# Last-group unit order: dense experts interleaved after every third slot, row transposes issued earlier and moved to another PSUM bank in the tail, index waits split

A Trainium2 kernel in raw Bass, reviewed for correctness before it was run.

## The reference

~~~python
import numpy as np
import jax
import jax.numpy as jnp
def _softmax(x, axis=-1):
    return jax.nn.softmax(x, axis=axis)
def _gelu(x):
    return jax.nn.gelu(x, approximate=True)
def _silu(x):
    return jax.nn.silu(x)
def _sigmoid(x):
    return jax.nn.sigmoid(x)
def _layernorm(x, axis=-1, eps=1e-05):
    m = jnp.mean(x, axis=axis, keepdims=True)
    v = jnp.var(x, axis=axis, keepdims=True)
    return (x - m) / jnp.sqrt(v + eps)
def _scatter_add(tgt, idx, src, axis=0):
    return tgt.at[idx].add(src)
def _segment_sum(src, seg, n):
    return jax.ops.segment_sum(src, seg, n)
kernel_name = 'mk_adaln_d1_jaxref_r8_7c14a1'
def setup_inputs(seed: int=0):
    np.random.seed(seed)
    _w = jnp.asarray
    def _L0_attn_setup():
        import jax, jax.numpy as jnp
        import numpy as np
        DIM, SSM, RNN = (128, 64, 128)
        key = jax.random.key(seed)
        ks = jax.random.split(key, 16)
        s = 0.02
        B, N = (8, 256)
        return {'x': jax.random.normal(ks[0], (B, N, DIM), jnp.float32), 'A': jax.random.normal(ks[1], (SSM, SSM), jnp.float32) * s, 'Bw': jax.random.normal(ks[2], (SSM, DIM), jnp.float32) * s, 'Bb': jnp.zeros((SSM,), jnp.float32), 'Cw': jax.random.normal(ks[3], (DIM, SSM), jnp.float32) * s, 'Cb': jnp.zeros((DIM,), jnp.float32), 'Dw': jax.random.normal(ks[4], (DIM, DIM), jnp.float32) * s, 'Db': jnp.zeros((DIM,), jnp.float32), 'W_ih': jax.random.normal(ks[5], (3 * RNN, DIM), jnp.float32) * s, 'b_ih': jnp.zeros((3 * RNN,), jnp.float32), 'W_hh': jax.random.normal(ks[6], (3 * RNN, RNN), jnp.float32) * s, 'b_hh': jnp.zeros((3 * RNN,), jnp.float32), 'proj_w': jax.random.normal(ks[7], (DIM, RNN), jnp.float32) * s, 'proj_b': jnp.zeros((DIM,), jnp.float32), 'gate_w': jax.random.normal(ks[8], (2, DIM), jnp.float32) * s, 'gate_b': jnp.zeros((2,), jnp.float32)}
    _L0_attn_in = _L0_attn_setup()
    def _L0_ffn_setup():
        import jax, jax.numpy as jnp
        import numpy as np
        B, S, H, E, DFF = (4, 512, 128, 8, 512)
        key = jax.random.key(seed)
        k0, k1, k2, k3 = jax.random.split(key, 4)
        hidden_states = jax.random.normal(k0, (B, S, H), dtype=jnp.float32)
        gate_w = jax.random.normal(k1, (E, H), dtype=jnp.float32) * 0.02
        w1 = jax.random.normal(k2, (E, H, DFF), dtype=jnp.float32) * 0.02
        b1 = jnp.zeros((E, DFF), dtype=jnp.float32)
        w2 = jax.random.normal(k3, (E, DFF, H), dtype=jnp.float32) * 0.02
        b2 = jnp.zeros((E, H), dtype=jnp.float32)
        return {'hidden_states': hidden_states, 'gate_w': gate_w, 'w1': w1, 'b1': b1, 'w2': w2, 'b2': b2}
    _L0_ffn_in = _L0_ffn_setup()
    _L0_c = _w((lambda *s: np.random.randn(*s).astype(np.float32) * 0.05)(8, 128))
    _L0_wmod = _w((lambda *s: np.random.randn(*s).astype(np.float32) * 0.05)(128, 6 * 128) * 128 ** (-0.5))
    _d = {'L0_attn_x': _L0_attn_in['x'], 'L0_attn_A': _L0_attn_in['A'], 'L0_attn_Bw': _L0_attn_in['Bw'], 'L0_attn_Bb': _L0_attn_in['Bb'], 'L0_attn_Cw': _L0_attn_in['Cw'], 'L0_attn_Cb': _L0_attn_in['Cb'], 'L0_attn_Dw': _L0_attn_in['Dw'], 'L0_attn_Db': _L0_attn_in['Db'], 'L0_attn_W_ih': _L0_attn_in['W_ih'], 'L0_attn_b_ih': _L0_attn_in['b_ih'], 'L0_attn_W_hh': _L0_attn_in['W_hh'], 'L0_attn_b_hh': _L0_attn_in['b_hh'], 'L0_attn_proj_w': _L0_attn_in['proj_w'], 'L0_attn_proj_b': _L0_attn_in['proj_b'], 'L0_attn_gate_w': _L0_attn_in['gate_w'], 'L0_attn_gate_b': _L0_attn_in['gate_b'], 'L0_ffn_gate_w': _L0_ffn_in['gate_w'], 'L0_ffn_w1': _L0_ffn_in['w1'], 'L0_ffn_b1': _L0_ffn_in['b1'], 'L0_ffn_w2': _L0_ffn_in['w2'], 'L0_ffn_b2': _L0_ffn_in['b2'], 'L0_c': _L0_c, 'L0_wmod': _L0_wmod}
    _x0 = _d['L0_attn_x']
    _d['L0_attn_x'] = jax.random.normal(jax.random.fold_in(jax.random.key(seed), 1), (8, 512, 128), dtype=_x0.dtype)
    del _x0
    return _d
def reference(L0_attn_x, L0_attn_A, L0_attn_Bw, L0_attn_Bb, L0_attn_Cw, L0_attn_Cb, L0_attn_Dw, L0_attn_Db, L0_attn_W_ih, L0_attn_b_ih, L0_attn_W_hh, L0_attn_b_hh, L0_attn_proj_w, L0_attn_proj_b, L0_attn_gate_w, L0_attn_gate_b, L0_ffn_gate_w, L0_ffn_w1, L0_ffn_b1, L0_ffn_w2, L0_ffn_b2, L0_c, L0_wmod):
    def _L0_attn_ref(x, A, Bw, Bb, Cw, Cb, Dw, Db, W_ih, b_ih, W_hh, b_hh, proj_w, proj_b, gate_w, gate_b):
        import jax, jax.numpy as jnp
        import numpy as np
        DIM, SSM, RNN = (128, 64, 128)
        B, N, D = x.shape
        R = W_hh.shape[1]
        bx = jnp.einsum('bnd,sd->bns', x, Bw) + Bb
        dx = jnp.einsum('bnd,ed->bne', x, Dw) + Db
        gx = jax.nn.sigmoid(jnp.einsum('bnd,gd->bng', x, gate_w) + gate_b)
        ih = jnp.einsum('bnd,rd->bnr', x, W_ih) + b_ih
        bx_t = jnp.swapaxes(bx, 0, 1)
        dx_t = jnp.swapaxes(dx, 0, 1)
        gx_t = jnp.swapaxes(gx, 0, 1)
        ih_t = jnp.swapaxes(ih, 0, 1)
        h_ssm0 = jnp.zeros((B, A.shape[0]), x.dtype)
        h_rnn0 = jnp.zeros((B, R), x.dtype)
        def step(carry, inp):
            h_ssm, h_rnn = carry
            bxt, dxt, gxt, iht = inp
            h_ssm = jax.nn.silu(h_ssm @ A.T + bxt)
            y_ssm = h_ssm @ Cw.T + Cb + dxt
            hh = h_rnn @ W_hh.T + b_hh
            i_r, i_z, i_n = jnp.split(iht, 3, axis=-1)
            h_r, h_z, h_n = jnp.split(hh, 3, axis=-1)
            r = jax.nn.sigmoid(i_r + h_r)
            z = jax.nn.sigmoid(i_z + h_z)
            n = jnp.tanh(i_n + r * h_n)
            h_rnn = (1.0 - z) * n + z * h_rnn
            y_rnn = h_rnn @ proj_w.T + proj_b
            fused = gxt[:, :1] * y_ssm + gxt[:, 1:2] * y_rnn
            return ((h_ssm, h_rnn), fused)
        _, out = jax.lax.scan(step, (h_ssm0, h_rnn0), (bx_t, dx_t, gx_t, ih_t))
        return jnp.swapaxes(out, 0, 1)
    def _L0_ffn_ref(hidden_states, gate_w, w1, b1, w2, b2):
        import jax, jax.numpy as jnp
        import numpy as np
        B, S, H, E, DFF = (4, 512, 128, 8, 512)
        b, s, h = hidden_states.shape
        x = hidden_states.reshape(-1, h)
        gate_logits = x @ gate_w.T
        gate_probs = jax.nn.softmax(gate_logits, axis=-1)
        expert_idx = jnp.argmax(gate_probs, axis=-1)
        expert_w = jnp.take_along_axis(gate_probs, expert_idx[:, None], axis=1)[:, 0]
        out = jnp.zeros_like(x)
        n_experts = w1.shape[0]
        for e in range(n_experts):
            ye = jax.nn.relu(x @ w1[e] + b1[e]) @ w2[e] + b2[e]
            sel = (expert_idx == e)[:, None]
            out = out + jnp.where(sel, ye * expert_w[:, None], 0.0)
        return out.reshape(b, s, h)
    x = L0_attn_x
    mod = (_silu(L0_c) @ L0_wmod).reshape(L0_c.shape[0], 6, 1, -1)
    sa, ca, ga, sb, cb, gb = (mod[:, 0], mod[:, 1], mod[:, 2], mod[:, 3], mod[:, 4], mod[:, 5])
    ga = (2 * (ga >= 0) - 1) * jnp.maximum(jnp.abs(ga), 0.25)
    gb = (2 * (gb >= 0) - 1) * jnp.maximum(jnp.abs(gb), 0.25)
    h = _layernorm(x, axis=-1) * (1 + ca) + sa
    x = x + ga * _L0_attn_ref(h, L0_attn_A, L0_attn_Bw, L0_attn_Bb, L0_attn_Cw, L0_attn_Cb, L0_attn_Dw, L0_attn_Db, L0_attn_W_ih, L0_attn_b_ih, L0_attn_W_hh, L0_attn_b_hh, L0_attn_proj_w, L0_attn_proj_b, L0_attn_gate_w, L0_attn_gate_b)
    h = _layernorm(x, axis=-1) * (1 + cb) + sb
    x = x + gb * _L0_ffn_ref(h, L0_ffn_gate_w, L0_ffn_w1, L0_ffn_b1, L0_ffn_w2, L0_ffn_b2)
    return x
_drawn_inputs = setup_inputs
def setup_inputs(seed=0):
    import zlib
    import numpy as np
    out = dict(_drawn_inputs(seed))
    spreads = {'L0_attn_Bb': (0.0, 0.8),
     'L0_attn_Cb': (0.0, 0.571),
     'L0_attn_Db': (0.0, 0.614),
     'L0_attn_b_ih': (0.0, 0.8),
     'L0_attn_b_hh': (0.0, 0.8),
     'L0_attn_proj_b': (0.0, 0.582),
     'L0_attn_gate_b': (0.0, 0.8),
     'L0_ffn_b1': (0.0, 0.8),
     'L0_ffn_b2': (0.0, 0.8)}
    factors = {'L0_attn_A': 8.0,
     'L0_attn_Bw': 8.0,
     'L0_attn_Cw': 8.0,
     'L0_attn_W_ih': 8.0,
     'L0_attn_W_hh': 8.0,
     'L0_attn_proj_w': 8.0,
     'L0_attn_gate_w': 8.0,
     'L0_ffn_gate_w': 8.0,
     'L0_ffn_w1': 8.0,
     'L0_ffn_w2': 8.0}
    for name, (base, spread) in spreads.items():
        noise = np.random.default_rng([zlib.crc32(name.encode()), seed]).standard_normal(out[name].shape)
        drawn = base * np.exp(spread * noise) if base else spread * noise
        out[name] = jnp.asarray(drawn.astype(out[name].dtype))
    for name, factor in factors.items():
        out[name] = (out[name] * factor).astype(out[name].dtype)
    return out
~~~

## The kernel before

This version passed the check below.

Parts that the change does not touch are left out, as marked.

~~~python
import concourse.bass as bass
from concourse import mybir
from contextlib import ExitStack
F32 = mybir.dt.float32
BF16 = mybir.dt.bfloat16
I32 = mybir.dt.int32
U32 = mybir.dt.uint32
ALU = mybir.AluOpType
ACT = mybir.ActivationFunctionType
AX = mybir.AxisListType
P = 128
B = 8
T = 16
NT = 32
SSM = 64
E = 8
FC = 4
EPS = 1e-5
BANK = 512
R_WIDE, N_WIDE, Z_WIDE, S_WIDE = 16, 32, 32, 128
HW = 32
KB = 3
W_HH, W_IH, W_B, W_DG = 0, 3 * P, 6 * P, 7 * P
W_PROJ = W_DG + P + 2
W_ROUTE = W_PROJ + P
W_MOD = W_ROUTE + E
W_ALL = W_MOD + 6 * P
BI_ALL = 2 * P + 2
CB_N, CB_IH, CB_HH = 0, 2, 5
CB_ALL = 8
C_ID, C_SCORE = 0, P
C_ALL = C_SCORE + E
Y_S, Y_G, Y_R = 0, P, P + 2
SEED_STEPS = 6
BIAS_STEPS = 9
SIZE = [6, 7, 7, 6, 5]
NG = len(SIZE)
FIRST = [sum(SIZE[:k]) for k in range(NG)]
GMAX = max(SIZE)
SMAX = GMAX + E - 1
SLOT0 = [sum(SIZE[:k]) + k * (E - 1) for k in range(NG + 1)]
NSLOT = SLOT0[NG]
ORDER = [("slot", n) for n in range(SLOT0[NG - 1])]
for i in range(SIZE[-1] + E - 1):
    ORDER.append(("slot", SLOT0[NG - 1] + i))
    if i % 4 == 3 and i // 4 < 2:
        ORDER.append(("expert", i // 4))
ORDER += [("expert", e) for e in range(sum(what == "expert" for what, _ in ORDER), E)]
SLOT_OF = {i: n for i, (what, n) in enumerate(ORDER) if what == "slot"}
EXPERT_OF = {i: n for i, (what, n) in enumerate(ORDER) if what == "expert"}
DISPATCH_STEPS = 10
PLACE_STEPS = 5
INDEX_STEPS = 6
BLOCKS = -(-(E * GMAX + E - 1) // FC) * FC
NBUF = 7
ND = 4
RING = 12
W_EXP = 2 * FC * P + FC + P
ENDED = (2, 2, 0, 0, 0, 0, 0, 0, 0, 1, 1, 0, 0, 0, 1, 0)
NEXT = (0, 0, 0, 0, 0, 0, 0, 1, 1, 0, 0, 1, 1, 1, 0, 0)
ROOM = 2
def taken(u):
    return (ENDED[u % T] if u >= T else 0) + (NEXT[u % T] if u < (NT - 1) * T else 0)
def group_of_tile(j):
    return max(k for k in range(NG) if FIRST[k] <= j)
def group_of_slot(n):
    return max(k for k in range(NG) if SLOT0[k] <= n)
def last_tile(k):
    return FIRST[k] + SIZE[k] - 1
NS = FIRST[-1] + SIZE[-1]
def place_at(j, n):
    if n < 2:
        return (j + 2) * T - 1
    return (j + 2) * T + (n - 2 if j + 2 < NT else 0)
def dispatch_at(k, n):
    at = (last_tile(k) + 2) * T
    return at + (2 + n if at < NT * T else 1 + n // 3)
def scatter_at(j):
    return (j + 2) * T + (4 if j + 2 < NT else 0)
def rows_at(k):
    return dispatch_at(k, DISPATCH_STEPS - 1) + 1
def schedule():
    at, u, used = {}, 0, 0
    def room(u):
        if u >= NT * T:
            return 3 if u < NT * T + T else 2
        return ROOM - taken(u)
    for k in range(NG):
        first, end = SLOT0[k], SLOT0[k + 1] if k < NG - 1 else len(ORDER)
        todo = [("X", first, 0)]
        for n in range(first, end):
            todo += [("A", n, 0), ("A", n, 1)]
            if n > first:
                todo += [("B", n - 1, 0), ("B", n - 1, 1)]
            todo += [("C", n, 0), ("C", n, 1)]
            if n + 1 < end and n + 1 in SLOT_OF:
                todo += [("X", n + 1, 0)]
            todo += [("D", n, 0), ("D", n, 1)]
        todo += [("B", end - 1, 0), ("B", end - 1, 1)]
        if rows_at(k) + 4 > u:
            u, used = rows_at(k) + 4, 0
        for i, what in enumerate(todo):
            if i == 1:
                u, used = u + 1, 0
            while used >= room(u):
                u, used = u + 1, 0
            at.setdefault(u, []).append(what)
            used += 1
    return at
UNITS = schedule()
Y_STEP = {SLOT_OF[i]: u for u, what in UNITS.items() for kind, i, second in what
          if kind == "B" and second and i in SLOT_OF}
Y_AT = {u: n for n, u in Y_STEP.items()}
def final_steps():
    gather, final, u, f = {}, {}, 0, 0
    for k in range(NG):
        done = Y_STEP[SLOT0[k + 1] - 1]
        for i in range(SIZE[k]):
            u = max(u + 1, done + 4)
            if u < NT * T:
                u += (9 - u) % (T if k < 2 else T // 2)
            if u >= NT * T:
                u = max(u, gather[FIRST[k] + i - 1] + (9 if k < NG - 1 else 3), NT * T + 13)
            gather[FIRST[k] + i] = u
            f = max(f + 1, u + (6 if u < NT * T else 12))
            final[FIRST[k] + i] = f
    return gather, final
GATHER_AT, FINAL_AT = final_steps()
TAIL = NT * T + 1
X_STEP = {SLOT_OF[i]: u for u, what in UNITS.items() for kind, i, second in what if kind == "X"}
U_END = max(max(FINAL_AT.values()), max(UNITS)) + 4
def adaln_kernel(nc, x, silu_in, weights, ssm_weights, w1, b1, w2, b2, col_bias, bias_a, bias_b,
                 bias_const, const, out):
    ctx = ExitStack()
    with ctx:
        def sb(name, shape, dt=F32):
            return ctx.enter_context(nc.sbuf_tensor(name, shape, dt))
        def bank(name):
            return ctx.enter_context(nc.psum_tensor(name, [P, 512], F32))
        def sem(name):
            return ctx.enter_context(nc.semaphore(name))
        x_sb = sb("x_sb", [P, NT * P])
        w_sb = sb("w_sb", [P, W_ALL])
        ws_sb = sb("ws_sb", [P, 2 * P])
        w_all = sb("w_all", [P, E, W_EXP])
        wx = sb("wx", [P, NBUF, W_EXP])
        wx1, wx2 = wx[:, :, 0:FC * P], wx[:, :, FC * P:2 * FC * P]
        bx1, bx2 = wx[:, :, 2 * FC * P:2 * FC * P + FC], wx[:, :, 2 * FC * P + FC:W_EXP]
        cb_sb = sb("cb_sb", [P, CB_ALL])
        gate_bias = sb("gate_bias", [P, 3])
        r_seed = sb("r_seed", [P, P])
        n_seed = sb("n_seed", [P, 2 * P])
        z_seed, s_seed = sb("z_seed", [P, P]), sb("s_seed", [P, P])
        const_sb = sb("const_sb", [P, C_ALL])
        ba_sb = sb("ba_sb", [KB, BI_ALL])
        bb_sb = sb("bb_sb", [KB, BI_ALL])
        bc_sb = sb("bc_sb", [KB, KB])
        part_f = sb("part_f", [KB, BI_ALL])
        part_b = sb("part_b", [KB, BI_ALL], BF16)
# ... lines 160 to 224 left out
        block_f = sb("block_f", [P, SMAX])
        expert = sb("expert", [P, NG, SMAX], I32)
        place = sb("place", [P, NG, SMAX], I32)
        index_f = sb("index_f", [P, 1])
        x_index = sb("x_index", [P, SMAX], U32)
# ... lines 230 to 233 left out
        y_index = sb("y_index", [P, SIZE[-1]], U32)
        xs_sb = sb("xs_sb", [P, NBUF, P])
        xT = sb("xT", [P, 2, P])
        hid_a = sb("hid_a", [P, 2, P])
        hid_b = sb("hid_b", [P, 2, P])
# ... lines 239 to 244 left out
        nr_bank = [bank("nr_bank0"), bank("nr_bank1")]
        z_bank, s_bank = bank("z_bank"), bank("s_bank")
        hid_bank = [bank("hid_bank_a"), bank("hid_bank_b")]
        y_bank = bank("y_bank")
        work = bank("work")
        rows = [nc.dram_tensor(f"rows{g}", (BLOCKS * P, P), F32) for g in range(3)]
        y_rows = nc.dram_tensor("y_rows", ((SIZE[-1] + E - 1) * P, P), F32)
# ... lines 252 to 263 left out
        r_seeded, n_seeded, z_seeded, s_seeded, seed_step = (
            sem("r_seeded"), sem("n_seeded"), sem("z_seeded"), sem("s_seeded"), sem("seed_step"))
        pre_n_ready, hs_ready, tanh_ready, h_ready = (
            sem("pre_n_ready"), sem("hs_ready"), sem("tanh_ready"), sem("h_ready"))
        ve1_done, ve2_done, rs1_ready, rs2_ready = sem("ve1_done"), sem("ve2_done"), sem("rs1_ready"), sem("rs2_ready")
        ln1_step, h1_ready = sem("ln1_step"), sem("h1_ready")
# ... lines 270 to 283 left out
        yg_loaded = [sem(f"yg_loaded{b}") for b in range(4)]
        x_filled, xT_ready = sem("x_filled"), sem("xT_ready")
        index_step = sem("index_step")
        last_loaded = [sem(f"last_loaded{b}") for b in range(NBUF)]
        w1a_ready, w1b_ready, relu_a_ready, relu_b_ready = (
            sem("w1a_ready"), sem("w1b_ready"), sem("relu_a_ready"), sem("relu_b_ready"))
        gate_ready, acc_step = sem("gate_ready"), sem("acc_step")
        w2_done, y_ready, fin_step, o_ready, stored = (
            sem("w2_done"), sem("y_ready"), sem("fin_step"), sem("o_ready"),
            [sem("stored0"), sem("stored1")])
        def ge(eng, s, n):
            if n > 0:
                eng.wait_ge(s, n)
        def exists(tile):
            return 0 <= tile < NT
        def steps(step):
            for u in range(U_END):
                step(u, u // T, u // T % 2, u % T)
        def below(n, b, m):
            return len(range(b, n, m)) if n > b else 0
        def r_cols(q, t, width=B):
            return nr_bank[1 - q][:, 2 * P + t * B:2 * P + t * B + width]
        def n_pairs(q, t, width=B):
            return nr_bank[q][:, 2 * t * B:2 * (t * B + width)].rearrange("p (b k) -> p b k", k=2)
        def h_of(q, t, width=B):
            return h_ring[:, q, t, 0:3 * width].rearrange("p (b m) -> p b m", m=3)[:, :, 2]
        def scan_data(pq, pt):
            return h_ring[:, pq, pt, 1:1 + 3 * B]
        def blocks(k):
            return rows[k % 3].ap().rearrange("(s p) d -> p s d", p=P)
        def bias1(i, chunk):
            if i in EXPERT_OF:
                return w_all[:, EXPERT_OF[i], 2 * FC * P + chunk:2 * FC * P + chunk + 1]
            return bx1[:, SLOT_OF[i] % NBUF, chunk:chunk + 1]
        def dense_y(e):
            return (nr_bank[0], nr_bank[1], z_bank, s_bank)[e % ND][:, 0:P]
        def z_cols(g, width=B):
            at = g % (2 * T) * B
            return z_bank[:, at:at + width]
        def s_cols(g, rows=P, width=B):
            at = g % (2 * T) * B
            return s_bank[0:rows, at:at + width]
        mod_sa, mod_ca, mod_ga, mod_sb, mod_cb, mod_gb = (mod[:, k * P:(k + 1) * P] for k in range(6))
        ident = const_sb[:, C_ID:C_ID + P]
        ones_tok = ones_bf[0:KB, :]
        block = ctx.enter_context(nc.Block())
        @block.sync
        def _(eng):
            eng.dma_start(ct_sb[:, :], silu_in[:, :]).then_inc(c_loaded, 16)
            eng.dma_start(x_sb[:, 0:2 * P], x[:, 0:2 * P]).then_inc(x0_loaded, 16)
            eng.dma_start(cb_sb[:, :], col_bias[:, :]).then_inc(s_loaded, 16)
            eng.dma_start(const_sb[:, :], const[:, :]).then_inc(s_loaded, 16)
            eng.dma_start(w_sb[:, 0:W_MOD], weights[:, 0:W_MOD]).then_inc(w_loaded, 16)
            eng.wait_ge(ws_cleared, 1)
            eng.dma_start(ws_sb[0:SSM, 0:SSM], ssm_weights[:, 0:SSM]).then_inc(w_loaded, 16)
            eng.dma_start(ws_sb[0:SSM, P:2 * P], ssm_weights[:, SSM:SSM + P]).then_inc(w_loaded, 16)
            eng.dma_start(ba_sb[:, :], bias_a[:, :]).then_inc(bias_loaded, 16)
            eng.dma_start(bb_sb[:, :], bias_b[:, :]).then_inc(bias_loaded, 16)
            eng.dma_start(bc_sb[:, :], bias_const[:, :]).then_inc(bias_loaded, 16)
            eng.dma_start(x_sb[:, 2 * P:], x[:, 2 * P:]).then_inc(x_loaded, 16)
# ... lines 344 to 353 left out
            def load_expert(n):
# ... lines 355 to 358 left out
                if n == 0:
                    eng.wait_ge(w_all_loaded, 64)
                e = eng.value_load(expert[0:1, k, s:s + 1], min_val=0, max_val=E - 1)
                eng.dma_start(wx[:, b:b + 1, :], w_all[:, bass.ds(e, 1), :]).then_inc(wx_loaded[b], 16)
                if k == NG - 1:
                    return
                if s == 0:
                    eng.wait_ge(scattered[k % 3], 16 * sum(SIZE[i] for i in range(k % 3, k + 1, 3)))
                at = block_of[n] = eng.value_load(place[0:1, k, s:s + 1], min_val=0, max_val=BLOCKS - 1)
                eng.dma_start(xs_sb[:, b:b + 1, :], blocks(k)[:, bass.ds(at, 1), :]).then_inc(xs_loaded[b], 16)
            def store_y(n):
                k, b = group_of_slot(n), n % NBUF
                ge(eng, y_ready, n + 1)
                if k == NG - 1:
                    s = n - SLOT0[k]
                    eng.dma_start(y_rows.ap()[s * P:(s + 1) * P, :], y_sb[:, b, :]).then_inc(y_stored[b], 16)
# ... lines 375 to 378 left out
            for n in range(NSLOT):
                k = group_of_slot(n)
                at = rows_at(k)
                if n >= NBUF:
                    at = max(at, Y_STEP[n - NBUF] + 1)
                load_at.setdefault(at, []).append(n)
            def step(u, c, q, t):
                if t == 0 and c in (2, 6):
                    ge(eng, h_ready, u)
                    zero_rows(1 if c == 2 else 2)
                if u - 1 in Y_AT:
                    store_y(Y_AT[u - 1])
                for n in load_at.get(u, []):
                    load_expert(n)
                for j in range(NS):
                    if u == FINAL_AT[j] + 3 and FINAL_AT[j] < TAIL:
                        ge(eng, o_ready, j + 1)
                        eng.dma_start(out[:, j * P:(j + 1) * P], o_sb[:, j % 2, :]).then_inc(stored[j % 2], 16)
# ... lines 397 to 400 left out
        def _(eng):
# ... lines 402 to 409 left out
            eng.memset(s_ring[:, 0, :, :], 0.0).then_inc(state_zeroed, 1)
            nc.gpsimd.iota(order_i[:, :], [[1, P]], base=0, channel_multiplier=-1).then_inc(iota_set, 1)
            nc.gpsimd.iota(count_i[:, :], [[1, 16]], base=0, channel_multiplier=0).then_inc(iota_set, 1)
            nc.gpsimd.iota(block_i[:, :], [[P, E * GMAX]], base=0, channel_multiplier=0).then_inc(iota_set, 1)
            eng.wait_ge(zeros_set, 3)
            def rstd(j, mv, ve, rs, step, ve_done, ready):
                ge(eng, step, 3 * j + 2)
                ge(eng, ready, j)
                nc.gpsimd.tensor_tensor(ve[:, :], mv[:, 1:2], eps[:, :], ALU.add).then_inc(ve_done, 1)
                ge(eng, ve_done, j + 1)
                nc.gpsimd.tensor_tensor(rs[:, :], ve[:, :], half[:, :], ALU.pow).then_inc(ready, 1)
            def index(tensor, j):
                return bass.IndirectOffsetOnAxis(ap=tensor[:, j:j + 1], axis=0)
            def scatter(j):
                k = group_of_tile(j)
                if j == FIRST[k]:
                    eng.wait_ge(rows_zeroed[k % 3], 16)
                    if k >= 3:
                        for b in range(4):
                            ge(eng, yg_loaded[b], 16 * below(FIRST[k - 2], b, 4))
                eng.wait_ge(placed, PLACE_STEPS * (j + 1))
                nc.gpsimd.indirect_dma_start(rows[k % 3].ap(), index(pos, j),
                                             h2_ring[:, j % RING, :], None).then_inc(scattered[k % 3], 16)
            def gather(j):
                k = group_of_tile(j)
                for b in range(NBUF):
                    ge(eng, y_stored[b], 16 * below(SLOT0[k + 1], b, NBUF))
                ge(eng, o_ready, j - 3)
                if k == NG - 1:
                    nc.gpsimd.indirect_dma_start(yg[:, j % 4, :], None, y_rows.ap(),
                                                 index(y_index, j - FIRST[k])).then_inc(yg_loaded[j % 4], 16)
                    return
                nc.gpsimd.indirect_dma_start(yg[:, j % 4, :], None,
                                             rows[k % 3].ap(), index(pos, j)).then_inc(yg_loaded[j % 4], 16)
            def load_rows(n):
                k, b = NG - 1, n % NBUF
                s = n - SLOT0[k]
                ge(eng, x_filled, n - NBUF + 1)
                if s == 0:
                    eng.wait_ge(index_step, INDEX_STEPS)
                    eng.wait_ge(scattered[k % 3], 16 * sum(SIZE[i] for i in range(k % 3, k + 1, 3)))
                nc.gpsimd.indirect_dma_start(xs_sb[:, b, :], None, rows[k % 3].ap(),
                                             index(x_index, s)).then_inc(last_loaded[b], 16)
            rstd(0, mv1, ve1, rs1, ln1_step, ve1_done, rs1_ready)
            def step(u, c, q, t):
                if t == 1 and exists(c + 1):
                    rstd(c + 1, mv1, ve1, rs1, ln1_step, ve1_done, rs1_ready)
                if t == 6 and exists(c - 1):
                    rstd(c - 1, mv2, ve2, rs2, ln2_step, ve2_done, rs2_ready)
                for n in range(SLOT0[NG - 1], NSLOT):
                    if u == max(rows_at(NG - 1) + 1, X_STEP[n] - 12):
                        load_rows(n)
                for j in range(NS):
                    if u == scatter_at(j):
                        ge(eng, h_ready, min(u, NT * T))
                        scatter(j)
                    if u == GATHER_AT[j]:
                        ge(eng, h_ready, min(u, NT * T))
                        gather(j)
            steps(step)
        @block.scalar
        def _(eng):
            eng.dma_start(w_sb[:, W_MOD:], weights[:, W_MOD:]).then_inc(m_loaded, 16)
            eng.wait_ge(zeros_set, 1)
            def clear(ring, first, end, width):
                nc.scalar.copy(ring[:, 1, first:end, :], zeros[:, 0:width].unsqueeze(1).to_broadcast(
                    [P, end - first, width])).then_inc(ring_cleared, 1)
            clear(h_ring, 0, 8, 3 * HW)
            eng.wait_ge(c_loaded, 16)
            nc.scalar.activation(ct_sig[:, :], ct_sb[:, :], ACT.Sigmoid).then_inc(ct_sig_done, 1)
            clear(h_ring, 8, T - 1, 3 * HW)
            clear(s_ring, 0, 8, S_WIDE)
            eng.wait_ge(mod_filled, 2)
            nc.scalar.copy(mod[:, 3 * P:6 * P], nr_bank[1][:, 0:3 * P]).then_inc(mod_copied, 1)
            def pre_transposed(j, q):
                ge(eng, h1T_filled, j + 1)
                nc.scalar.copy(h1T[:, q, :], work[:, 0:P]).then_inc(h1T_ready, 1)
            def seed_r(q):
                nc.scalar.copy(r_cols(q, 0, P), r_seed[:, :]).then_inc(r_seeded, 1)
            def seed_z(q):
                nc.scalar.copy(z_bank[:, q * P:(q + 1) * P], z_seed[:, :]).then_inc(z_seeded, 1)
            def seed_s(q):
                nc.scalar.copy(s_bank[:, q * P:(q + 1) * P], s_seed[:, :]).then_inc(s_seeded, 1)
            def exponentials(j):
                ge(eng, ld_ready, j + 1)
                ge(eng, onehot_ready, j)
                nc.scalar.activation(sp[:, :], ld[:, :], ACT.Sigmoid).then_inc(sp_ready, 1)
                nc.scalar.activation(sn[:, :], ld[:, :], ACT.Sigmoid, scale=-1.0).then_inc(sp_ready, 1)
            def seed_n_part(q, part):
                half = slice(part * P, (part + 1) * P)
                nc.scalar.copy(nr_bank[q][:, half], n_seed[:, half]).then_inc(n_seeded, 1)
            def leave_psum(kind, i):
                if kind == "X":
                    n = SLOT_OF[i]
                    ge(eng, x_filled, n + 1)
                    nc.scalar.copy(xT[:, n % 2, :], hid_bank[0][:, P:2 * P]).then_inc(xT_ready, 1)
                else:
                    h = kind == "C"
                    ge(eng, w1a_ready, 2 * i + h + 1)
                    nc.scalar.activation(hid_a[:, h, :], hid_bank[0][:, 0:P], ACT.Relu,
                                         bias=bias1(i, 2 * h)).then_inc(relu_a_ready, 1)
            def step(g, c, q, t):
                pq, pt = (q, t - 1) if t else (1 - q, T - 1)
                if exists(c):
                    ge(eng, r_ready, g + 1)
                    nc.scalar.activation(r_fac[:, t % 2, :, 1], r_cols(q, t),
                                         ACT.Sigmoid).then_inc(rn_ready, 1)
                if 0 < g <= NT * T:
                    ge(eng, s_ready, g)
                    if t == 5 and exists(c + 1):
                        seed_s(1 - q)
                    nc.scalar.activation(s_fac[0:SSM, :], s_cols(g - 1, SSM), ACT.Sigmoid).then_inc(s_fac_ready, 1)
                late = [(kind, n) for place, (kind, n, second) in enumerate(UNITS.get(g - 1, []))
                        if place > 0 and not second and kind in "XAC"]
                full = exists(c) and t in (2, 5, 12)
                for kind, n in late:
                    if kind == "C" or not full:
                        leave_psum(kind, n)
                j = c - 1
                if exists(j):
                    if t == 2:
                        ge(eng, y_filled, j + 1)
                        nc.scalar.activation(g_sb[:, :], work[:, Y_G:Y_G + 2], ACT.Sigmoid).then_inc(gates_ready, 1)
                    if t == 12:
                        exponentials(j)
# ... lines 535 to 553 left out
                if exists(j):
                    if t == 0:
                        ge(eng, h_ready, c * T)
                        nc.scalar.copy(h_hist[:, :].rearrange("p (t b) -> p t b", b=B),
                                       h_ring[:, 1 - q, :, 0:3 * B].rearrange("p t (b m) -> p t b m", m=3)[:, :, :, 2]
                                       ).then_inc(h_hist_ready, 1)
                        ge(eng, hs_ready, c * T)
                        nc.scalar.copy(s_hist[:, :].rearrange("p (t b) -> p t b", b=B),
                                       s_ring[:, 1 - q, :, 0:B]).then_inc(s_hist_ready, 1)
                    if t == 2:
# ... lines 564 to 566 left out
                    if t == 9:
                        ge(eng, h2T_filled, j + 1)
                        nc.scalar.copy(h2T[:, 1 - q, :], work[:, 0:P]).then_inc(h2T_ready, 1)
                if exists(c + 1) and t == 7:
                    pre_transposed(c + 1, 1 - q)
# ... lines 572 to 574 left out
                for j in range(NS):
                    if g == FINAL_AT[j] + 3 and FINAL_AT[j] >= TAIL:
                        store_out(j)
            def store_out(j):
# ... lines 579 to 594 left out
        def _(eng):
# ... lines 596 to 724 left out
            def place_rows(j, n):
                done = PLACE_STEPS * j
                before_j = block_row[:, :, 0] if j in FIRST else next_row[:, j - 1, :]
                if n == 0:
                    ge(eng, rank_filled, j + 1)
# ... lines 730 to 742 left out
            def lay_out(k, n):
# ... lines 744 to 772 left out
                if n == 9:
                    nc.vector.tensor_scalar(expert[:, k, 0:s], expert_f[:, 0:s], float(E - 1), None,
                                            ALU.min).then_inc(dispatch, 1)
            def indices(n):
                k, m, s = NG - 1, SIZE[-1], SIZE[-1] + E - 1
                if n == 0:
                    ge(eng, dispatch, DISPATCH_STEPS * NG)
                    nc.vector.tensor_scalar(x_index[:, 0:s], place[:, k, 0:s], float(P), index_f[:, 0:1],
                                            ALU.mult, ALU.subtract).then_inc(index_step, 1)
                if n == 1:
                    nc.vector.tensor_tensor(before_slot[:, :], end_slot[:, :], n_slots[:, :],
                                            ALU.subtract).then_inc(index_step, 1)
                if n == 2:
                    ge(eng, index_step, 2)
                    nc.vector.scalar_tensor_tensor(out=shift[:, :], in0=before_slot[:, :], scalar=float(P),
                                                   in1=block_row[:, :, 0], op0=ALU.mult,
                                                   op1=ALU.subtract).then_inc(index_step, 1)
                if n == 3:
                    ge(eng, index_step, 3)
                    nc.vector.tensor_tensor(own_shift[:, :, :], onehot[:, FIRST[k]:FIRST[k] + m, :],
                                            shift[:, :].unsqueeze(1).to_broadcast([P, m, E]),
                                            ALU.mult).then_inc(index_step, 1)
                if n == 4:
                    ge(eng, index_step, 4)
                    nc.vector.reduce_sum(tile_shift[:, :], own_shift[:, :, :], AX.X).then_inc(index_step, 1)
                if n == 5:
                    ge(eng, index_step, 5)
                    nc.vector.tensor_tensor(y_index[:, :], pos[:, FIRST[k]:FIRST[k] + m], tile_shift[:, :],
                                            ALU.add).then_inc(index_step, 1)
            def step(g, c, q, t):
                if g == 0:
                    eng.wait_ge(mod_ready, 1)
                if g == T:
                    eng.wait_ge(x_loaded, 16)
                    eng.wait_ge(ring_cleared, 7)
                pq, pt = (q, t - 1) if t else (1 - q, T - 1)
                k = t % 2
                if exists(c):
# ... lines 811 to 818 left out
                if exists(c):
                    ge(eng, tanh_ready, g + 1)
                    nc.vector.tensor_tensor_scan(h_ring[:, q, t, 0:3 * B],
                                                 z_fac[:, k, :, :].rearrange("p b m -> p (b m)"),
                                                 scan_data(pq, pt), 0.0, ALU.mult, ALU.add).then_inc(h_ready, 1)
                j = c - 1
                if exists(j):
# ... lines 826 to 841 left out
                    if 10 <= t <= 13:
                        route(j, 1 - q, t)
                if c == NT and 5 <= t < 5 + INDEX_STEPS:
                    indices(t - 5)
                if c == NT and t == 13:
# ... lines 847 to 850 left out
                if c == NT + 1 and t < E:
# ... lines 852 to 854 left out
                    if t == 0:
                        nc.vector.tensor_scalar(acc[:, :], b2_e, gate[:, 0:1], None, ALU.mult).then_inc(acc_step, 1)
                    else:
                        nc.vector.scalar_tensor_tensor(out=acc[:, :], in0=b2_e, scalar=gate[:, t:t + 1],
                                                       in1=acc[:, :], op0=ALU.mult, op1=ALU.add).then_inc(acc_step, 1)
# ... lines 860 to 863 left out
                for i in range(NS):
                    for n in range(PLACE_STEPS):
                        if g == place_at(i, n):
                            place_rows(i, n)
                for i in range(NG):
                    for n in range(DISPATCH_STEPS):
                        if g == dispatch_at(i, n):
# ... lines 871 to 874 left out
                for kind, i, second in UNITS.get(g, []):
                    if second and kind in "AC":
                        h = kind == "C"
                        ge(eng, w1b_ready, 2 * i + h + 1)
                        nc.vector.tensor_scalar(hid_b[:, h, :], hid_bank[1][:, 0:P], bias1(i, 2 * h + 1), 0.0,
                                                ALU.add, ALU.max).then_inc(relu_b_ready, 1)
                    if second and kind == "B" and i in EXPERT_OF:
# ... lines 882 to 884 left out
                        nc.vector.scalar_tensor_tensor(out=acc[:, :], in0=dense_y(e), scalar=gate[:, e:e + 1],
                                                       in1=acc[:, :], op0=ALU.mult, op1=ALU.add).then_inc(acc_step, 1)
                    if second and kind == "B" and i in SLOT_OF:
                        n = SLOT_OF[i]
                        ge(eng, w2_done, 2 * i + 2)
                        ge(eng, y_stored[n % NBUF], 16 * (n // NBUF))
# ... lines 891 to 909 left out
            nc.vector.tensor_tensor(o_sb[:, j % 2, :], fin_g[:, :], x_sb[:, j * P:(j + 1) * P],
                                    ALU.add).then_inc(o_ready, 1)
        @block.tensor
        def _(eng):
            mm = nc.tensor.matmul
            def fill(filled):
                mm(filled[:, :], zeros[:, 0:P], zeros[:, :], start=True, stop=True).then_inc(bank_filled, 1)
# ... lines 917 to 921 left out
            for k in range(2):
                mm(nr_bank[k][:, 0:3 * P], ct_tok[:, :], w_sb[:, W_MOD + k * 3 * P:W_MOD + (k + 1) * 3 * P],
                   start=False, stop=True, skip_group_check=True).then_inc(mod_filled, 1)
            fill(z_bank)
            def pre(j, q, part):
                if part == 0:
                    ge(eng, h1_ready, j + 1)
                    nc.tensor.transpose(work[:, 0:P], h1[:, :], ident).then_inc(h1T_filled, 1)
                if part == 1:
                    ge(eng, n_seeded, 2 * j + 2)
# ... lines 932 to 938 left out
                if part == 3:
                    ge(eng, z_seeded, j + 1)
                    mm(z_bank[:, q * P:(q + 1) * P], w_sb[:, W_IH + P:W_IH + 2 * P], h1T[:, q, :],
                       start=False, stop=True, skip_group_check=True)
                if part == 4:
# ... lines 944 to 946 left out
            eng.wait_ge(s_loaded, 32)
            pre(0, 0, 0)
            fill(s_bank)
            eng.wait_ge(w_loaded, 48)
            for part in range(1, 5):
                pre(0, 0, part)
            eng.wait_ge(state_zeroed, 7)
            def state_space(g, pq, pt):
                return mm(s_cols(g, width=S_WIDE), ws_sb[:, 0:P], s_ring[:, pq, pt, :],
                          start=False, stop=True, skip_group_check=True)
            def count_of(kinds, u, place):
                return sum(kind in kinds and second
                           for at, what in UNITS.items() if at <= u
                           for i, (kind, n, second) in enumerate(what) if at < u or i < place)
            def hold_clock(u, place, width):
                ge(eng, relu_b_ready, count_of("AC", u, place))
                mm(hid_bank[1][:, 0:width], ident, w_sb[:, W_MOD:W_MOD + width], start=True, stop=True)
            def unit(kind, i, second):
                h = kind in "CB"
                at = (2 * h + second) * P
                dense = i in EXPERT_OF
                e, n = EXPERT_OF.get(i), SLOT_OF.get(i)
                b = None if dense else n % NBUF
                if kind == "X":
                    first = SLOT0[NG - 1]
                    if n < first:
                        eng.wait_ge(xs_loaded[b], 16 * (n // NBUF + 1))
                    else:
                        eng.wait_ge(last_loaded[b], 16 * ((n - first) // NBUF + 1))
                    ge(eng, relu_a_ready, 2 * i)
                    nc.tensor.transpose(hid_bank[0][:, P:2 * P], xs_sb[:, b, :], ident).then_inc(x_filled, 1)
                    return
                if kind in "AC":
                    if kind == "A" and not second:
                        if dense:
                            ge(eng, h2T_ready, NT)
                        else:
                            eng.wait_ge(wx_loaded[b], 16 * (n // NBUF + 1))
                            ge(eng, xT_ready, n + 1)
                    ge(eng, (relu_a_ready, relu_b_ready)[second], 2 * i + h)
                    mm(hid_bank[second][:, 0:P], w_all[:, e, at:at + P] if dense else wx1[:, b, at:at + P],
                       h2T[:, (NT - 1) % 2, :] if dense else xT[:, n % 2, :],
                       start=True, stop=True).then_inc((w1a_ready, w1b_ready)[second], 1)
                    return
                if kind == "D" and not second:
                    if not dense:
                        ge(eng, y_ready, n)
                    elif e == 0:
                        ge(eng, hs_ready, NT * T)
                        ge(eng, h_ready, NT * T)
                    elif e >= ND:
                        ge(eng, acc_step, E + e - ND + 1)
                ge(eng, (relu_a_ready, relu_b_ready)[second], 2 * i + h + 1)
                last = mm(dense_y(e) if dense else y_bank[:, 0:P], (hid_a, hid_b)[second][:, h, :],
                          w_all[:, e, FC * P + at:FC * P + at + P] if dense else wx2[:, b, at:at + P],
                          start=kind == "D" and not second, stop=kind == "B" and second > 0)
                if second:
                    last.then_inc(w2_done, 1)
            def repeated(columns):
                return columns.unsqueeze(1).to_broadcast([P, P // E, E])
            def tile_work(c, q, t, g):
                j = c - 1
                if exists(j):
# ... lines 1010 to 1023 left out
                    if t == 9:
                        ge(eng, h2_ready, j + 1)
                        if exists(c + 1):
                            ge(eng, h1T_ready, c + 2)
                        nc.tensor.transpose(work[:, 0:P], h2_ring[:, j % RING, :], ident).then_inc(h2T_filled, 1)
                    if t == 10:
                        ge(eng, h2T_ready, j + 1)
# ... lines 1031 to 1047 left out
            def step(g, c, q, t):
                if g == T:
                    eng.wait_ge(bias_step, BIAS_STEPS)
                    eng.wait_ge(ones_set, 1)
                    eng.wait_ge(ring_cleared, 7)
                pq, pt = (q, t - 1) if t else (1 - q, T - 1)
                if exists(c):
                    ge(eng, h_ready, g)
                    if t in (2, 3) and exists(c + 1):
                        ge(eng, n_seeded, 2 * c + 1 + t)
# ... lines 1058 to 1093 left out
def kernel(**inputs):
# ... lines 1095 to 1114 left out
    def rows(*parts):
        return np.tile(np.concatenate(parts), (KB, 1))
# ... lines 1117 to 1122 left out
    arrays = dict(x=x, silu_in=a["c"].T, weights=weights, ssm_weights=ssm_weights, w1=w1, b1=b1, w2=w2, b2=np.tile(a["ffn_b2"].reshape(-1), (P, 1)),
# ... lines 1124 to 1126 left out
    for name, array in arrays.items():
        array = np.ascontiguousarray(array)
        feeds[f"in_{name}"] = array
        args.append(nc.dram_tensor(f"in_{name}", array.shape, mybir.dt.from_np(array.dtype),
                                   kind="ExternalInput").ap())
    args.append(nc.dram_tensor("out_0", (P, NT * P), F32, kind="ExternalOutput").ap())
# ... lines 1133 to 1137 left out
~~~

## The change

The change shortens the tail after the recurrence. Three dense experts instead of two are interleaved with the last group's slots, and each slot's row transpose is issued before the preceding unit's C matmuls so that `xT` is ready sooner. Tail transposes go to `z_bank`, which the finished scan no longer needs, so they need not wait for the relus that read `hid_bank[0]`. The first row gather waits only for `x_index`, and the wait for all index steps moves to the final gather.

~~~diff
--- before.py
+++ after.py
@@ -42,10 +42,10 @@
 NSLOT = SLOT0[NG]
 ORDER = [("slot", n) for n in range(SLOT0[NG - 1])]
 for i in range(SIZE[-1] + E - 1):
     ORDER.append(("slot", SLOT0[NG - 1] + i))
-    if i % 4 == 3 and i // 4 < 2:
-        ORDER.append(("expert", i // 4))
+    if i % 3 == 2 and i // 3 < 4:
+        ORDER.append(("expert", i // 3))
 ORDER += [("expert", e) for e in range(sum(what == "expert" for what, _ in ORDER), E)]
 SLOT_OF = {i: n for i, (what, n) in enumerate(ORDER) if what == "slot"}
 EXPERT_OF = {i: n for i, (what, n) in enumerate(ORDER) if what == "expert"}
 DISPATCH_STEPS = 10
@@ -91,10 +91,12 @@
         for n in range(first, end):
             todo += [("A", n, 0), ("A", n, 1)]
             if n > first:
                 todo += [("B", n - 1, 0), ("B", n - 1, 1)]
+            if k == NG - 1 and n + 1 in SLOT_OF:
+                todo += [("X", n + 1, 0)]
             todo += [("C", n, 0), ("C", n, 1)]
-            if n + 1 < end and n + 1 in SLOT_OF:
+            if k < NG - 1 and n + 1 < end:
                 todo += [("X", n + 1, 0)]
             todo += [("D", n, 0), ("D", n, 1)]
         todo += [("B", end - 1, 0), ("B", end - 1, 1)]
         if rows_at(k) + 4 > u:
@@ -126,8 +128,9 @@
             final[FIRST[k] + i] = f
     return gather, final
 GATHER_AT, FINAL_AT = final_steps()
 TAIL = NT * T + 1
+TAIL_X = TAIL + 1
 X_STEP = {SLOT_OF[i]: u for u, what in UNITS.items() for kind, i, second in what if kind == "X"}
 U_END = max(max(FINAL_AT.values()), max(UNITS)) + 4
 def adaln_kernel(nc, x, silu_in, weights, ssm_weights, w1, b1, w2, b2, col_bias, bias_a, bias_b,
                  bias_const, const, out):
@@ -310,8 +313,10 @@
         def scan_data(pq, pt):
             return h_ring[:, pq, pt, 1:1 + 3 * B]
         def blocks(k):
             return rows[k % 3].ap().rearrange("(s p) d -> p s d", p=P)
+        def rows_bank(n):
+            return hid_bank[0][:, P:2 * P] if X_STEP[n] < TAIL_X else z_bank[:, 0:P]
         def bias1(i, chunk):
             if i in EXPERT_OF:
                 return w_all[:, EXPERT_OF[i], 2 * FC * P + chunk:2 * FC * P + chunk + 1]
             return bx1[:, SLOT_OF[i] % NBUF, chunk:chunk + 1]
@@ -435,8 +440,9 @@
                 for b in range(NBUF):
                     ge(eng, y_stored[b], 16 * below(SLOT0[k + 1], b, NBUF))
                 ge(eng, o_ready, j - 3)
                 if k == NG - 1:
+                    eng.wait_ge(index_step, INDEX_STEPS)
                     nc.gpsimd.indirect_dma_start(yg[:, j % 4, :], None, y_rows.ap(),
                                                  index(y_index, j - FIRST[k])).then_inc(yg_loaded[j % 4], 16)
                     return
                 nc.gpsimd.indirect_dma_start(yg[:, j % 4, :], None,
@@ -445,9 +451,9 @@
                 k, b = NG - 1, n % NBUF
                 s = n - SLOT0[k]
                 ge(eng, x_filled, n - NBUF + 1)
                 if s == 0:
-                    eng.wait_ge(index_step, INDEX_STEPS)
+                    eng.wait_ge(index_step, 1)
                     eng.wait_ge(scattered[k % 3], 16 * sum(SIZE[i] for i in range(k % 3, k + 1, 3)))
                 nc.gpsimd.indirect_dma_start(xs_sb[:, b, :], None, rows[k % 3].ap(),
                                              index(x_index, s)).then_inc(last_loaded[b], 16)
             rstd(0, mv1, ve1, rs1, ln1_step, ve1_done, rs1_ready)
@@ -501,9 +507,9 @@
             def leave_psum(kind, i):
                 if kind == "X":
                     n = SLOT_OF[i]
                     ge(eng, x_filled, n + 1)
-                    nc.scalar.copy(xT[:, n % 2, :], hid_bank[0][:, P:2 * P]).then_inc(xT_ready, 1)
+                    nc.scalar.copy(xT[:, n % 2, :], rows_bank(n)).then_inc(xT_ready, 1)
                 else:
                     h = kind == "C"
                     ge(eng, w1a_ready, 2 * i + h + 1)
                     nc.scalar.activation(hid_a[:, h, :], hid_bank[0][:, 0:P], ACT.Relu,
@@ -972,10 +978,13 @@
                     if n < first:
                         eng.wait_ge(xs_loaded[b], 16 * (n // NBUF + 1))
                     else:
                         eng.wait_ge(last_loaded[b], 16 * ((n - first) // NBUF + 1))
-                    ge(eng, relu_a_ready, 2 * i)
-                    nc.tensor.transpose(hid_bank[0][:, P:2 * P], xs_sb[:, b, :], ident).then_inc(x_filled, 1)
+                    if X_STEP[n] < TAIL_X:
+                        ge(eng, relu_a_ready, 2 * i)
+                    else:
+                        ge(eng, h_ready, NT * T)
+                    nc.tensor.transpose(rows_bank(n), xs_sb[:, b, :], ident).then_inc(x_filled, 1)
                     return
                 if kind in "AC":
                     if kind == "A" and not second:
                         if dense:
~~~

## The check

The check is the build for the chip, then a run in the instruction-level simulator with its race detector on. The run must end, and the outputs must be finite and agree with the reference within bounds. The ways it can end:

A. it passes
B. a data race: two accesses to the same memory (SBUF, PSUM or DRAM) that nothing orders, a PSUM bank conflict among them
C. a semaphore race: a wait that different increments can meet, or an increment or clear that is not ordered with a wait and can change what the wait sees
D. deadlock or hang: instructions wait on each other for ever, whether the build finds the cycle, the simulator stops, or the run times out
E. NaN or inf turns up in an output or on the way
F. wrong values: finite, but they differ from the reference by more than the check allows
G. a read of memory that was never written or still holds another tile's data, or an access out of bounds
H. the build refuses the kernel: no space, an operand or instruction that the hardware rules do not allow, or a check of the builder such as low-precision accumulation
I. the chip stops the program with an error

## The review, before the run

**Schedule, with numbers.** `SLOT0[4]` = 54, `NSLOT` = 66 and `rows_at(4)` = 517. By the room table, group 3 fills its last units at 3 per step and ends at step 524. `X` of order index 54 therefore lands at 525, and every last-group `X_STEP` is at least 514 (`TAIL_X`). All of these transposes go to `z_bank[:, 0:P]`, as do group 3's late ones. The new order is slots at 54-56, e0 at 57, slots at 58-60, e1 at 61, slots at 62-64, e2 at 65, slots at 66-68, then e3 to e7 at 69-73.

**`z_bank` against the scan.** Tail transposes wait `ge(eng, h_ready, NT * T)`. The last scan consumes `z_fac`, so its increment implies that the z columns were read. Safe.

**`z_bank` from one X to the next.** `A` of a slot waits `xT_ready` for that slot before the next `X` is issued, so the ScalarE copy has left the bank. Safe.

**`z_bank` against the dense experts.** This is the least trustworthy place. `dense_y(e)` returns `(nr_bank[0], nr_bank[1], z_bank, s_bank)[e % ND][:, 0:P]`, so expert 2 accumulates into exactly the columns that `rows_bank` uses. Before, only experts 0 and 1 ran among the slots, and transposes stayed in `hid_bank[0]`. Now expert 2 sits at index 65 with three slots still to come. The TensorE order is:

A65, B64, X66, C65, D65, A66, B65, X67, C66, ...

- X66 writes `z_bank[:, 0:P]`, and ScalarE copies it to `xT`. D65 then writes the same columns with `start=True`. D65 has `e == 2`, so neither the `e == 0` nor the `e >= ND` wait applies. Its only wait is `relu_a_ready >= 2*65+1 = 131`, which is A65's relu; ScalarE issues that before the X66 copy. C65 waits for the same 131. The `xT_ready` wait comes only at A66, after D65. Nothing orders the ScalarE read against the TensorE write.
- B65's second matmul raises `w2_done` to 132, and VectorE then reads `dense_y(2)` in its `scalar_tensor_tensor`. The next TensorE instruction in the unit list is X67, in the same step 578. It waits for `last_loaded` and `h_ready` at 512, both long met, and not for `acc_step`. It overwrites the columns while VectorE reads them.

Both pairs are on the same bytes from different engines, and also break the PSUM bank rule in the Trainium skill's "PSUM — Partial Sum Buffer" page. No X falls between D65 and B65, so the accumulation itself is not split. Expert 6 also uses `z_bank`, but no X follows it.

**Deadlock.** X now precedes C, so the old `ge(eng, relu_a_ready, 2 * i)` would wait for a relu not yet fed. That branch is taken only below step 514, where X still follows C. B57's second half is at 543, after the `acc` seeding at 528-535. Expert 4's wait for `acc_step` E+1 needs only e0. No cycle found.

**`xT`, `hid_a`, `hid_b`.** `xT[:, n % 2]` is rewritten only after `x_filled`, which follows the A and C of two slots earlier on TensorE. The hidden halves keep their order A, D, next A, B, next C. Safe.

**Index waits.** `x_index` is written by the first `index_step` increment, and VectorE increments in order, so `wait_ge(index_step, 1)` suffices. `y_index` is covered by the new wait for `INDEX_STEPS` in `gather`. Safe.

**Buffers.** `load_rows` waits `x_filled` at `n - NBUF + 1`, so `xs_sb` is free. `wx` loads follow `Y_STEP`. `y_bank` keeps `ge(eng, y_ready, n)`. Safe.

**Shapes, dtypes, bounds.** The transpose output is fp32 [128, 128] in one bank, and all sizes are unchanged. `z_bank` has been written before.

**Numerics.** The arithmetic is unchanged. If the overlap lost data, values would be wrong, but the race detector comes first.

Chances: A 5%, B 87%, C 2%, D 2%, E 0.5%, F 2%, G 0.5%, H 0.5%, I 0.5%.

Forecast: B

## The result

The version failed with a data race.

~~~text
PsumBankConflict: PSUM bank conflict (core 0): Activation READ(z_bank) and the earlier PE WRITE(z_bank) both use PSUM bank 2, partitions 0-31, and nothing orders them: the earlier instruction is PE instruction #3203 and engine Activation is only synchronized with PE instructions through #3199. Two engines may not access one 2048-byte PSUM bank within the same 32-partition quadrant at the same time, reads included and whether or not their bytes overlap (here partitions 0-127 on PE and 0-127 on Activation): the bank is one single-ported RAM per partition and the hardware does not arbitrate. On trn2 the NEFF runs to completion and NRT reports TRAINIUM_NC_ERROR_TYPE_PSUM_COLLISION (NRT_EXEC_COMPLETED_WITH_ERR, code 1004), a colliding read can return corrupted data and a colliding Activation or DVE write is mostly dropped; measured for every pairing of a PE write, an Activation read or write and a DVE read or write in one block, clean across quadrants and across banks. Order the two with a semaphore wait, or put them on different banks. (neuron-cc's scheduler fences such pairs, in a pass concourse does not run; Tile serializes the accesses to each PSUM bank.)
Prior Instruction I-19845 :  PE Matmult wait:S[relu_b_ready]>=131 out=[dt.float32@z_bank_set:[[512, 128], [1, 128]]] in=[dt.float32@w_all_set+2952:[[9248, 128], [1, 128]], dt.float32@hid_b_set:[[256, 128], [1, 128]]] start_tensor_calc=False stop_tensor_calc=False tile_size=(128, 128) tile_position=(0, 0)  update:S[w2_done]++1
Current Instruction I-8298 : ACT TensorCopy wait:S[x_filled]>=64 out=[dt.float32@xT_set+128:[[256, 128], [1, 128]]] in=[dt.float32@z_bank_set:[[512, 128], [1, 128]]]  update:S[xT_ready]++1
~~~

## The repair

A later version passed the same check. Against the failing version:

~~~diff
--- before.py
+++ after.py
@@ -315,19 +315,19 @@
         def blocks(k):
             return rows[k % 3].ap().rearrange("(s p) d -> p s d", p=P)
         def rows_bank(n):
             return hid_bank[0][:, P:2 * P] if X_STEP[n] < TAIL_X else z_bank[:, 0:P]
         def bias1(i, chunk):
             if i in EXPERT_OF:
                 return w_all[:, EXPERT_OF[i], 2 * FC * P + chunk:2 * FC * P + chunk + 1]
             return bx1[:, SLOT_OF[i] % NBUF, chunk:chunk + 1]
         def dense_y(e):
-            return (nr_bank[0], nr_bank[1], z_bank, s_bank)[e % ND][:, 0:P]
+            return (nr_bank * 3 + [z_bank, s_bank])[e][:, 0:P]
         def z_cols(g, width=B):
             at = g % (2 * T) * B
             return z_bank[:, at:at + width]
         def s_cols(g, rows=P, width=B):
             at = g % (2 * T) * B
             return s_bank[0:rows, at:at + width]
         mod_sa, mod_ca, mod_ga, mod_sb, mod_cb, mod_gb = (mod[:, k * P:(k + 1) * P] for k in range(6))
         ident = const_sb[:, C_ID:C_ID + P]
         ones_tok = ones_bf[0:KB, :]
@@ -997,20 +997,20 @@
                        h2T[:, (NT - 1) % 2, :] if dense else xT[:, n % 2, :],
                        start=True, stop=True).then_inc((w1a_ready, w1b_ready)[second], 1)
                     return
                 if kind == "D" and not second:
                     if not dense:
                         ge(eng, y_ready, n)
                     elif e == 0:
                         ge(eng, hs_ready, NT * T)
                         ge(eng, h_ready, NT * T)
-                    elif e >= ND:
-                        ge(eng, acc_step, E + e - ND + 1)
+                    elif 2 <= e < 6:
+                        ge(eng, acc_step, E + e - 1)
                 ge(eng, (relu_a_ready, relu_b_ready)[second], 2 * i + h + 1)
                 last = mm(dense_y(e) if dense else y_bank[:, 0:P], (hid_a, hid_b)[second][:, h, :],
                           w_all[:, e, FC * P + at:FC * P + at + P] if dense else wx2[:, b, at:at + P],
                           start=kind == "D" and not second, stop=kind == "B" and second > 0)
                 if second:
                     last.then_inc(w2_done, 1)
             def repeated(columns):
                 return columns.unsqueeze(1).to_broadcast([P, P // E, E])
             def tile_work(c, q, t, g):
~~~

## Which parts matter

Each of these was run through the same check:

- only the part of the repair at lines 324 to 324 (from `return (nr_bank[0], nr_bank[1], z_bank, s_bank)[e % ND][:, 0:P]`) of the failing version: passed the check
- only the part of the repair at lines 1006 to 1007 (from `elif e >= ND:`) of the failing version: failed with a data race, as before

## Why

**The fault.** Two parts of the change meet in `z_bank[:, 0:P]`. The new `rows_bank` sends every transpose from step `TAIL_X` on to those columns. The unchanged `dense_y(e)` returns `(nr_bank[0], nr_bank[1], z_bank, s_bank)[e % ND][:, 0:P]`, so expert 2 accumulates in the same columns. The new `ORDER` rule, `if i % 3 == 2 and i // 3 < 4:`, places expert 2 among the slots that still need transposes. Under the old rule only experts 0 and 1 were interleaved, and no transpose used `z_bank`.

**Which trips.** The last group starts at order index 54. Slots take 54-56, expert 0 takes 57, slots 58-60, expert 1 takes 61, slots 62-64, expert 2 takes 65, and slots 63-65 take 66-68. The message fits this exactly:

- The PE write reads `w_all` at 2952. One expert is `W_EXP` = 1156 wide, and 2952 = 2·1156 + 512 + 128. That is expert 2, second half of D.
- Its wait is `relu_b_ready>=131`, which is 2·65 + 0 + 1, so i = 65.
- The Activation copy waits `x_filled>=64`, so n = 63, the slot at index 66. Its output `xT_set+128` is `xT[:, 1, :]`, and 63 is odd.

**The order of events.** PE runs X66, C65 (two matmuls), D65 (two matmuls), then A66. The PE numbers agree: Activation is synchronized through #3199, and #3203 is four later, as D65's second matmul is after X66.

D65 waits only for `relu_a_ready` and `relu_b_ready` at 131, the relus of A65. Neither says that ScalarE has copied X66 out. The first waits that do are both at A66, after D65: `ge(eng, xT_ready, n + 1)` and `relu_a_ready` at 132, the relu of C65. D65's first matmul uses `start=True`, so it replaces the transposed rows. The message lists D65's second matmul as the earlier access and the copy as the current one.

The code holds a second unordered pair. VectorE reads `dense_y(2)` after B65, and X67 writes the bank next without waiting for `acc_step`. The run stopped before showing it.

**The repair.** `return (nr_bank * 3 + [z_bank, s_bank])[e][:, 0:P]` alone passed the check. Experts 0 to 5 now alternate between the two `nr_bank`s. `z_bank` goes to expert 6 at index 72, after the last transpose at index 68, whose copy A68 has waited for. Both pairs are gone, because the accesses no longer share a bank. This cures the fault rather than silencing the check.

The changed wait, `elif 2 <= e < 6:` with `E + e - 1`, failed on its own. For expert 2 it waits until expert 0's product has been accumulated, which says nothing about ScalarE's copy.

With the new banks, that wait names the reuse correctly: for e from 2 to 5, expert e takes the bank of e - 2. The old `E + e - ND + 1` names e - 4, and experts 2 and 3 get no wait. The first line passes without the new wait because reuse is at least two units apart. VectorE accumulates expert unit i before the relu of C(i+1), and A(i+2)'s second matmul waits for that relu before D(i+2). The closest case is expert 3 at index 69 and expert 5 at 71. The new wait is therefore redundant in this order, but makes the dependency explicit.

**Not settled.** How far apart the two accesses would lie in time on a chip, and whether the values would have been wrong, is not run.

## On a chip

Yes, it would do harm if the two accesses overlap or come in the wrong order: the PSUM page of the Trainium skill and the tool message both say that a PE write meeting a ScalarE read in one bank and quadrant raises a collision error and can return wrong data. Even without a collision, D65 can replace the transposed rows before ScalarE copies them, as the code's waits allow. How often this would happen on a chip is not run.

## The review in hindsight

The review named the fault, the letter and the two accesses, ScalarE's copy of X66 and D65's write. The deciding step was listing every user of the bank newly given to transposes, finding `dense_y` among them, and numbering the new `ORDER` until expert 2 fell at index 65 with three slots left.

It then took the wait of D65's first matmul and asked which event it proves: "Its only wait is `relu_a_ready >= 2*65+1 = 131`, which is A65's relu". The second matmul, the one the tool reported, waits for `relu_b_ready` at the same 131, a VectorE relu that also says nothing about the copy. The review did not spell out that wait, but the conclusion is unaffected.

Its second pair, VectorE's read of `dense_y(2)` against X67, holds by the code, though the run ended before it could be reported.

## What to carry to other kernels

When a change moves a result to a PSUM bank because its main user has finished, list every other user of that bank, including those chosen by an index expression such as `[e % ND]`. When the same change also reorders work, number the new order and check which of those users now fall between the new writes and reads. For each wait before a reuse, ask which engine raises the semaphore and at which instruction: a wait for an earlier relu does not show that a later copy on the same engine has left the bank.
